# A change to a kernel

A Trainium2 kernel in raw Bass. Each change is traced through the code before it is run; then its result is given, and at the end why.

## The kernel

This version passes the check below. Parts that the changes do not touch are left out, as marked.

~~~python
import concourse.bass as bass
from concourse import mybir
from contextlib import ExitStack
class Count:
    def __init__(self, sem, per, base=0):
        self.sem, self.per, self.base = sem, per, base
    def at(self, g, k):
        return g * self.per + k + self.base
def metaformer_block(nc, x, W_in, conv_w, conv_b, dt_bias, A_log, D, ln_g, ln_b, W_out,
                     gate_w, gate_b, W1, b1, W2, b2, out):
    f32, f32r, bf16 = mybir.dt.float32, mybir.dt.float32r, mybir.dt.bfloat16
    ALU, ACT, AX = mybir.AluOpType, mybir.ActivationFunctionType, mybir.AxisListType
    B, C, HH, WW = x.shape
    DI = W_out.shape[1]
    NH = A_log.shape[0]
    HD = DI // NH
    NS = (conv_w.shape[0] - DI) // 2
    E, _, F = W1.shape
    L = HH * WW
    GI = 4
    NG = B // GI
    P = 128
    HT = 2 * L
    TJ = HT // P
    NT = 2 * TJ
    TAPS = 9
    PH, PW = HH + 2, WW + 2
    BC = 2 * NS
    OW = C + 1
    PARTS = 3
    x_v = x.rearrange("(g q b) c h w -> g q c b (h w)", q=2, b=2)
    out_v = out.rearrange("(g q b) c h w -> g q c b (h w)", q=2, b=2)
    cw_v = conv_w.rearrange("o a kh kw -> o (a kh kw)")
    def column(v):
        return v.rearrange("(n a) -> n a", a=1)
    def rows(v, n):
        return v.rearrange("(a n) -> a n", a=1).broadcast_to([n, v.shape[0]])
    ctx = ExitStack()
    with ctx:
        def sb(name, shape, dt=f32):
            return ctx.enter_context(nc.sbuf_tensor(name, shape, dt))
        def sem(name):
            return ctx.enter_context(nc.semaphore(name))
        def count(name, per, base=0):
            return Count(sem(name), per, base)
        ident = sb("ident", [P, P])
        identb = sb("identb", [P, P], bf16)
        identr = sb("identr", [P, 3 * P], f32r)
        centring = sb("centring", [P, P])
        wx_raw = sb("wx_raw", [P, C])
# ... lines 51 to 62 left out
        w1_raw = sb("w1_raw", [P, E, F])
        w2 = sb("w2", [F, E, C])
        b1_raw = sb("b1_raw", [E, F])
        b2_raw = sb("b2_raw", [PARTS * E, C])
        gw = sb("gw", [P, E])
        gb = sb("gb", [P, E])
        tapw = sb("tapw", [P, TAPS + 1, C])
# ... lines 70 to 81 left out
        w1h = sb("w1h", [P, E, F], f32r)
        w1l = sb("w1l", [P, E, F], f32r)
        b1T = sb("b1T", [F, E])
        b2p = sb("b2p", [P, PARTS, C], bf16)
        b2f = sb("b2f", [PARTS * E, 2, C])
        selc = sb("selc", [P, 2, E])
        sel = sb("sel", [P, E, P], bf16)
        rank = sb("rank", [P, E])
        halves = sb("halves", [P, NT])
        xin = sb("xin", [P, HT])
# ... lines 92 to 136 left out
        pe_ = sb("pe_", [P, NT, E])
# ... lines 138 to 141 left out
        o1 = sb("o1", [P, NT, E])
        lg2 = sb("lg2", [P, NT, E])
        o2 = sb("o2", [P, NT, E])
        cw = sb("cw", [P, NT, E])
        cr = sb("cr", [P, 2, NT, E])
        cwp = sb("cwp", [P, NT, P], bf16)
        cwT = sb("cwT", [P, 2, HT], bf16)
        bst = [sb(f"bst{q}", [P, HT], f32r) for q in range(2)]
        bcw = sb("bcw", [P, 2, HT], bf16)
        hid = [sb(f"hid{k}", [P, 2, HT]) for k in range(2)]
        hw = [sb(f"hw{k}", [P, 2, HT]) for k in range(2)]
        ost = sb("ost", [P, HT])
        pf = ctx.enter_context(nc.psum_tensor("pf", [P, 4, HT], f32))
        ph = [ctx.enter_context(nc.psum_tensor(f"ph{q}", [P, HT], f32)) for q in range(2)]
        pc = ctx.enter_context(nc.psum_tensor("pc", [P, HT], f32))
        pa = ctx.enter_context(nc.psum_tensor("pa", [P, HT], f32))
# ... lines 158 to 160 left out
        d_exp = sem("d_exp")
        d_wbd = sem("d_wbd")
        d_dt = sem("d_dt")
        MIX, CONV, EXP = 5, 1 + 2 * GI, 6 + PARTS
        POOL_ALL, ACT_ALL = 19 + E, 9
        i_pool = sem("i_pool")
        i_dve = sem("i_dve")
        i_pe = sem("i_pe")
# ... lines 169 to 174 left out
        CENTRE = (0, 2)
# ... lines 176 to 202 left out
        o_pow = count("o_pow", 1)
        fst_in = [count(f"fst_in{q}", 1) for q in range(2)]
        gate_ps = count("gate_ps", 1)
        rt = count("rt", 25)
        rt_tanh = count("rt_tanh", 1)
        cw_t = count("cw_t", 1)
        cwT_in = count("cwT_in", 1)
        bst_in = count("bst_in", 2)
        bcw_in = count("bcw_in", 1)
        opened = count("opened", 1)
        hid_ps = count("hid_ps", 2 * E)
        hid_in = count("hid_in", 2 * E, 1)
        cwb = count("cwb", 2 * E)
        hw_in = count("hw_in", 2 * E, 1)
        done = count("done", E, 1)
        ost_in = count("ost_in", 1, 1)
        PLAN = [("router", "residual"), ("mixer", "turn"), ("back", 0), ("back", 1), ("mixer", "keep"),
# ... lines 220 to 229 left out
        BUSY = {"norm1": 2, "low1": 2, "centre2": 4, "var2": 3, "norm2": 3, "low2": 2, "route": 2, "z": 4,
                "busy0": 3, "busy1": 5, "busy2": 1, "busy3": 5, "busy4": 2, "busy5": 5}
        PROLOGUE = [("mixer", "turn"), ("mixer", "keep"), ("mixer", "var1"), ("setup", "tapsa"),
# ... lines 233 to 251 left out
        EPILOGUE = [("back", 0), ("back", 1), ("router", "residual"), ("back", 2), ("router", "sum"),
# ... lines 253 to 257 left out
        def run(eng, front, back, end, setup=lambda step: None):
            for part, step in PROLOGUE:
                if part == "setup":
                    setup(step)
                else:
                    front(step, 1 if part == "mixer1" else 0)
            end(None, 0)
            with eng.Fori(0, NG - 2) as i:
                for part, step in PLAN:
                    if part == "back":
                        back(step // 2, step % 2, i)
                    else:
                        front(step, i + 1 if part == "router" else i + 2)
                end(i, i + 1)
            for part, step in EPILOGUE:
                if part == "back":
                    back(step // 2, step % 2, NG - 2)
                else:
                    front(step, NG - 1)
            end(NG - 2, NG - 1)
            for u in range(2 * E):
                back(u // 2, u % 2, NG - 1)
            end(NG - 1, None)
        def mixer_bank(k, grp):
            return ph[k][:] if isinstance(grp, int) and grp == 1 else pf[:, 2 + k, :]
        def later(eng, c, grp, k):
            if not (isinstance(grp, int) and grp == 0):
                eng.wait_ge(c.sem, c.at(grp - 1, k))
        def first(grp):
            return isinstance(grp, int) and grp == 0
        def interior(t):
            return t[:, :, 1:1 + HH, 1:1 + WW]
        block = ctx.enter_context(nc.Block())
        @block.sync
        def _(sp):
            sp.sem_inc(x_out.sem, 1)
            def load(grp):
                later(sp, turned, grp, 2)
                for q in range(2):
                    sp.dma_start(xin[C * q:C * q + C, :].rearrange("c (b l) -> c b l", b=2),
                                 x_v[grp, q]).then_inc(x_in.sem, 16)
            load(0)
            sp.dma_start(wx_raw[:], W_in[DI:2 * DI, :]).then_inc(d_proj, 16)
            sp.dma_start(cw_x[:], cw_v[0:DI, :]).then_inc(d_proj, 16)
            sp.dma_start(wz_raw[:], W_in[0:DI, :]).then_inc(d_proj, 16)
            sp.wait_ge(i_pool, 1)
            sp.dma_start(wbd_raw[0:BC + NH, :, :],
                         W_in[2 * DI:2 * DI + BC + NH, :].unsqueeze(1).broadcast_to([BC + NH, 2, C])).then_inc(d_wbd, 16)
            sp.dma_start(dtb[:], rows(dt_bias, P)).then_inc(d_dt, 16)
            sp.dma_start(alog[:], rows(A_log, P)).then_inc(d_dt, 16)
            for i in range(GI):
                sp.dma_start(cw_bc[BC * i:BC * i + BC, :], cw_v[DI:DI + BC, :]).then_inc(d_bc, 16)
            for i in range(GI):
                sp.dma_start(cb_bc[BC * i:BC * i + BC, :], column(conv_b)[DI:DI + BC, :]).then_inc(d_bc, 16)
            sp.dma_start(cb_x[:], column(conv_b)[0:DI, :]).then_inc(d_bc, 16)
            sp.dma_start(wo_raw[:], W_out).then_inc(d_mix, 16)
            sp.dma_start(lng[:], rows(ln_g, C)).then_inc(d_mix, 16)
            sp.dma_start(lnb[:], column(ln_b)).then_inc(d_mix, 16)
            sp.dma_start(dskip[:], column(D).unsqueeze(1).broadcast_to([NH, HD, 1])).then_inc(d_mix, 16)
            sp.dma_start(b1_raw[:], b1).then_inc(d_mix, 16)
            load(1)
            sp.dma_start(gb[:], rows(gate_b, P)).then_inc(d_exp, 16)
            for r in range(2):
                sp.dma_start(gw[C * r:C * r + C, :], gate_w).then_inc(d_exp, 16)
            for r in range(2):
                sp.dma_start(w1_raw[C * r:C * r + C, :, :], W1.rearrange("e c f -> c e f")).then_inc(d_exp, 16)
            for r in range(PARTS):
                sp.dma_start(b2_raw[E * r:E * r + E, :], b2).then_inc(d_exp, 16)
            sp.dma_start(w2[:], W2.rearrange("e f c -> f e c")).then_inc(d_exp, 16)
            with sp.Fori(0, NG - 2) as i:
                load(i + 2)
            sp.wait_ge(x_out.sem, x_out.at(NG - 1, 32))
        @block.gpsimd
        def _(pool):
            pool.memset(wbd_raw[:], 0.0).then_inc(i_pool, 1)
            pool.memset(ident[:], 0.0).then_inc(i_pool, 1)
            pool.wait_ge(i_pool, 2)
            pool.affine_select(out=ident[:], in_=ident[:], compare_op=ALU.not_equal, fill=1.0, base=0,
                               pattern=[[-1, P]], channel_multiplier=1).then_inc(i_pool, 1)
            pool.memset(halves[:], -0.5).then_inc(i_pool, 1)
            pool.memset(centring[:], 0.0).then_inc(i_pool, 1)
            pool.wait_ge(i_pool, 5)
            for r in range(P // C):
                pool.memset(centring[C * r:C * r + C, C * r:C * r + C], -1.0 / C).then_inc(i_pool, 1)
            pool.wait_ge(i_pool, 7)
            pool.tensor_tensor(centring[:], centring[:], ident[:], ALU.add).then_inc(i_pool, 1)
            pool.memset(identr[:].bitcast(f32), 0.0).then_inc(i_pool, 1)
            pool.wait_ge(i_pool, 9)
            pool.tensor_copy(identr[:, P:2 * P], ident[:]).then_inc(i_pool, 1)
            pool.memset(pad[0][:].bitcast(f32), 0.0).then_inc(i_pool, 1)
            pool.memset(pad[1][:].bitcast(f32), 0.0).then_inc(i_pool, 1)
            pool.memset(bcp[:], 0.0).then_inc(i_pool, 1)
            pool.memset(bT[:], 0.0).then_inc(i_pool, 1)
            pool.memset(kv[:], 0.0).then_inc(i_pool, 1)
            def setup(step):
                if step == "low":
                    pool.memset(cwp[:], 0.0).then_inc(i_pool, 1)
                    pool.memset(b2p[:], 0.0).then_inc(i_pool, 1)
                    pool.memset(ones[:], 1.0 / DI).then_inc(i_pool, 1)
                    for e in range(E):
                        pool.memset(rank[:, e:e + 1], float(E - e)).then_inc(i_pool, 1)
                    pool.tensor_copy(identb[:], ident[:]).then_inc(i_pool, 1)
            def power(n, grp):
                pool.wait_ge(ln_dve[n].sem, ln_dve[n].at(grp, CENTRE[n] + 2))
                pool.tensor_tensor(ln[n]["r"][:], ln[n]["ve"][:], halves[:], ALU.pow).then_inc(ln_pow[n].sem, 1)
            def front(step, grp):
                if step == "var1":
                    power(0, grp)
                elif step == "var2":
                    power(1, grp)
                elif step == "xpc":
                    pool.wait_ge(kept.sem, kept.at(grp, 1))
                    if first(grp):
                        pool.wait_ge(i_act, ACT_ALL - 1)
                    later(pool, o_dve, grp, 6)
                    pool.tensor_tensor(xpc[:], xtok[:], c0[:].unsqueeze(1).broadcast_to([P, NT, C]),
                                       ALU.add).then_inc(xpc_in.sem, 1)
                elif step == "output1":
                    pool.wait_ge(o_dve.sem, o_dve.at(grp, 4))
                    pool.tensor_tensor(gr[:], ge[:].rearrange("p j q -> p (j q)"), halves[:],
                                       ALU.pow).then_inc(o_pow.sem, 1)
            run(pool, front, lambda e, q, grp: None, lambda grp, nxt: None, setup)
        @block.scalar
        def _(act):
            act.sem_inc(hid_in.sem, 1)
            act.sem_inc(ost_in.sem, 1)
            def setup(step):
                if step == "taps_in":
                    for n, bank in ((1, ph[1]), (3, pa)):
                        act.wait_ge(i_pe, n + 1)
                        act.activation(wT[:, n].rearrange("p s t o -> p (s t o)"), bank[:],
                                       ACT.Copy).then_inc(i_act, 1)
                    act.wait_ge(i_pe, 6)
                    act.activation(wbd[:], pf[:, 1, 0:2 * BC], ACT.Copy).then_inc(i_act, 1)
                elif step == "alog":
                    act.wait_ge(d_dt, 16 * 2)
                    act.activation(expA[:], alog[:], ACT.Exp).then_inc(i_act, 1)
                elif step == "norm_t":
                    act.wait_ge(i_pe, 7)
                    act.activation(wo[:, 0:C], pf[:, 0, 0:C], ACT.Copy).then_inc(i_act, 1)
                    act.activation(woT[:], pf[:, 0, C:2 * C], ACT.Copy).then_inc(i_act, 1)
                    act.activation(b1T[:], pf[:, 0, 2 * C:2 * C + E], ACT.Copy).then_inc(i_act, 1)
                elif step == "c0":
                    act.wait_ge(i_pe, 8)
                    act.activation(c0[:], pa[:, 0:C], ACT.Copy).then_inc(i_act, 1)
                elif step == "experts":
                    act.wait_ge(d_exp, 16 * EXP)
                    act.activation(w1h[:], w1_raw[:], ACT.Copy).then_inc(i_act, 1)
            def high(n, grp):
                act.wait_ge(ln_dve[n].sem, ln_dve[n].at(grp, CENTRE[n] + 3))
                later(act, split[n], grp, 2)
                act.activation(ln[n]["hl"][:, :, 0, :], ln[n]["xn"][:], ACT.Copy)\
                   .then_inc(ln_high[n].sem, 1)
            def silu(k, out_, bank, bias, grp):
                act.wait_ge(zx.sem, zx.at(grp, k))
                later(act, y_dve, grp, 4)
                if k == 1 and first(grp):
                    act.wait_ge(d_bc, 16 * CONV)
                act.activation(out_, bank, ACT.Silu, bias=bias).then_inc(zx_up.sem, 1)
            def states(q, grp):
                act.wait_ge(kv_ps.sem, kv_ps.at(grp, 1))
                later(act, y_ps, grp, 2)
                for i in (2 * q, 2 * q + 1):
                    rws = slice(BC * i, BC * i + BC)
                    act.activation(kv[rws, i, :], mixer_bank(0, grp)[rws, 0:DI], ACT.Copy).then_inc(kv_in.sem, 1)
            def gated(q, grp):
                act.wait_ge(y_dve.sem, y_dve.at(grp, 2 * q + 2))
                later(act, o_ps, grp, 2)
                act.activation(gsq[:, q, :], g[:, q, :], ACT.Square).then_inc(gsq_in.sem, 1)
# ... lines 427 to 480 left out
            def back(e, q, grp):
                n = 2 * e + q
                act.wait_ge(hid_ps.sem, hid_ps.at(grp, n + 1))
                act.wait_ge(hw_in.sem, hw_in.at(grp, max(n - 3, 0)))
                act.activation(hid[e % 2][:, q, :], ph[q][:], ACT.Gelu, bias=b1T[:, e:e + 1]).then_inc(hid_in.sem, 1)
            def end(grp, nxt):
                if nxt is not None:
                    for q in range(2):
                        if grp is not None:
                            act.wait_ge(hid_ps.sem, hid_ps.at(grp, 2 * E))
                        act.wait_ge(fst_in[q].sem, fst_in[q].at(nxt, 1))
                        act.activation(bst[q][:], fst[q][:].bitcast(f32), ACT.Copy).then_inc(bst_in.sem, 1)
                if grp is not None:
                    act.wait_ge(done.sem, done.at(grp, E))
                    act.wait_ge(x_out.sem, x_out.at(grp, 0))
                    act.activation(ost[:], pa[:], ACT.Copy).then_inc(ost_in.sem, 1)
                    act.wait_ge(ost_in.sem, ost_in.at(grp, 1))
                    for q in range(2):
                        act.dma_start(out_v[grp, q],
                                      ost[C * q:C * q + C, :].rearrange("c (b l) -> c b l", b=2)).then_inc(x_out.sem, 16)
            run(act, front, back, end, setup)
        @block.vector
        def _(dve):
            dve.sem_inc(hw_in.sem, 1)
            def bcast(t, n):
                return t.unsqueeze(2).broadcast_to([P, t.shape[1], n])
            def setup(step):
                if step in ("tapsa", "tapsb"):
                    dve.wait_ge(d_proj, 16 * 3)
                    for t in range(4) if step == "tapsa" else range(4, TAPS):
                        dve.tensor_scalar(tapw[:, t, :], wx_raw[:], cw_x[:, t:t + 1], None, ALU.mult).then_inc(i_dve, 1)
                    if step == "tapsa":
                        return
                    dve.tensor_copy(tapw[:, TAPS, :], wz_raw[:]).then_inc(i_dve, 1)
                    dve.wait_ge(i_dve, 10)
                    for r in range(2):
                        dve.tensor_copy(taps_h[:, :, r, :], tapw[:]).then_inc(i_dve, 1)
                elif step == "low":
                    dve.wait_ge(i_dve, 12)
                    for r in range(2):
                        dve.tensor_tensor(taps_l[:, :, r, :], tapw[:], taps_h[:, :, r, :].bitcast(f32),
                                          ALU.subtract)\
                           .then_inc(i_dve, 1)
                elif step == "taps_in":
                    for n, bank in ((0, ph[0][:]), (2, pc[:]), (4, pf[:, 0, :])):
                        dve.wait_ge(i_pe, n + 1)
                        dve.tensor_copy(wT[:, n].rearrange("p s t o -> p (s t o)"),
                                        bank).then_inc(i_dve, 1)
                elif step == "norm":
                    dve.wait_ge(d_mix, 16 * MIX)
                    dve.tensor_tensor(wg[:], wo_raw[:], lng[:], ALU.mult).then_inc(i_dve, 1)
                    dve.wait_ge(i_dve, 18)
                    dve.reduce_sum(wgs[:], wg[:], axis=AX.X).then_inc(i_dve, 1)
                    dve.wait_ge(i_dve, 19)
                    dve.scalar_tensor_tensor(out=wgc[:], in0=wgs[:, 0:1].broadcast_to([C, DI]), scalar=-1.0 / DI,
                                             in1=wg[:], op0=ALU.mult, op1=ALU.add).then_inc(i_dve, 1)
                    dve.tensor_copy(lnbB[:], lnb[:, 0:1].broadcast_to([DI, P])).then_inc(i_dve, 1)
                    dve.memset(wo[:, C:OW], 1.0 / DI).then_inc(i_dve, 1)
                elif step == "experts":
                    dve.wait_ge(i_pool, POOL_ALL)
                    dve.tensor_tensor(selc[:, 0], ident[:, 0:E], ident[:, E:2 * E], ALU.add).then_inc(i_dve, 1)
                    dve.wait_ge(i_dve, 23)
                    dve.tensor_tensor(selc[:, 1], selc[:, 0], ident[:, 2 * E:3 * E], ALU.add).then_inc(i_dve, 1)
                    dve.wait_ge(i_dve, 24)
                    dve.tensor_copy(sel[:], selc[:, 1].unsqueeze(2).broadcast_to([P, E, P])).then_inc(i_dve, 1)
                    dve.wait_ge(d_exp, 16 * EXP)
                    dve.wait_ge(i_act, 9)
                    dve.tensor_tensor(w1l[:], w1_raw[:], w1h[:].bitcast(f32), ALU.subtract).then_inc(i_dve, 1)
                    R = PARTS * E
                    dve.tensor_copy(b2p[0:R, 0, :], b2_raw[:]).then_inc(i_dve, 1)
                    dve.wait_ge(i_dve, 27)
                    dve.tensor_tensor(b2f[:, 0], b2_raw[:], b2p[0:R, 0, :], ALU.subtract).then_inc(i_dve, 1)
                    dve.wait_ge(i_dve, 28)
                    dve.tensor_copy(b2p[0:R, 1, :], b2f[:, 0]).then_inc(i_dve, 1)
                    dve.wait_ge(i_dve, 29)
                    dve.tensor_tensor(b2f[:, 1], b2f[:, 0], b2p[0:R, 1, :], ALU.subtract).then_inc(i_dve, 1)
                    dve.wait_ge(i_dve, 30)
                    dve.tensor_copy(b2p[0:R, 2, :], b2f[:, 1]).then_inc(i_dve, 1)
            def centre2(grp):
                t, c, src = ln[1], ln_dve[1], x2[:]
                dve.reduce_sum(t["s1"][:], src, axis=AX.X).then_inc(c.sem, 1)
                later(dve, ln_sq[1], grp, 1)
                dve.wait_ge(c.sem, c.at(grp, 1))
                dve.scalar_tensor_tensor(out=t["xc"][:], in0=bcast(t["s1"][:], C), scalar=-1.0 / C, in1=src,
                                         op0=ALU.mult, op1=ALU.add).then_inc(c.sem, 1)
            def variance(n, grp):
                t, c = ln[n], ln_dve[n]
                dve.wait_ge(ln_sq[n].sem, ln_sq[n].at(grp, 1))
                dve.reduce_sum(t["s2"][:], t["sq"][:], axis=AX.X).then_inc(c.sem, 1)
                dve.wait_ge(c.sem, c.at(grp, CENTRE[n] + 1))
                dve.tensor_scalar(t["ve"][:], t["s2"][:], 1.0 / C, 1e-6 if n == 0 else 1e-5,
                                  ALU.mult, ALU.add).then_inc(c.sem, 1)
            def normalise(n, grp):
                t, c = ln[n], ln_dve[n]
                dve.wait_ge(ln_pow[n].sem, ln_pow[n].at(grp, 1))
                xc = t["xc"][:] if n else mixer_bank(0, grp).rearrange("p (t c) -> p t c", c=C)
                dve.tensor_tensor(t["xn"][:], xc, bcast(t["r"][:], C), ALU.mult).then_inc(c.sem, 1)
            def low(n, grp):
                t, c = ln[n], ln_dve[n]
                dve.wait_ge(ln_high[n].sem, ln_high[n].at(grp, 1))
                dve.tensor_tensor(t["hl"][:, :, 1, :], t["xn"][:], t["hl"][:, :, 0, :].bitcast(f32),
                                  ALU.subtract).then_inc(c.sem, 1)
            def convolve(row, grp):
                if row == 0:
# ... lines 585 to 599 left out
                def after(k):
                    dve.wait_ge(c.sem, c.at(grp, k))
                def term(k, m):
                    after(6 + k)
                    dve.scalar_tensor_tensor(out=dtp[:], in0=dtp[:], scalar=1.0 / m, in1=dtq[:],
                                             op0=ALU.add, op1=ALU.mult).then_inc(c.sem, 1)
# ... lines 606 to 635 left out
                def after(k):
                    dve.wait_ge(rt.sem, rt.at(grp, k))
# ... lines 638 to 651 left out
            def route1(grp):
                def after(k):
                    dve.wait_ge(rt.sem, rt.at(grp, k))
# ... lines 655 to 659 left out
                dve.scalar_tensor_tensor(out=lg2[:], in0=o1[:], scalar=-1e30, in1=ld[:],
                                         op0=ALU.mult, op1=ALU.add).then_inc(rt.sem, 1)
                after(8)
                dve.scalar_tensor_tensor(out=pe_[:], in0=th[:], scalar=1.0, in1=td[:],
                                         op0=ALU.add, op1=ALU.mult).then_inc(rt.sem, 1)
                after(9)
                dve.reduce_max(m1[:], lg2[:], axis=AX.X).then_inc(rt.sem, 1)
                after(10)
                dve.reduce_sum(ps_[:], pe_[:], axis=AX.X).then_inc(rt.sem, 1)
                after(11)
                dve.tensor_tensor(lg2[:], lg2[:], bcast(m1[:], E), ALU.subtract).then_inc(rt.sem, 1)
                after(12)
                dve.reciprocal(pr[:], ps_[:]).then_inc(rt.sem, 1)
            def route2(grp):
                rankB = rank[:].unsqueeze(1).broadcast_to([P, NT, E])
                def after(k):
                    dve.wait_ge(rt.sem, rt.at(grp, k))
                after(13)
                dve.scalar_tensor_tensor(out=k1[:], in0=lg2[:], scalar=0.0, in1=rankB,
                                         op0=ALU.is_ge, op1=ALU.mult).then_inc(rt.sem, 1)
                after(14)
                dve.tensor_tensor(pe_[:], pe_[:], bcast(pr[:], E), ALU.mult).then_inc(rt.sem, 1)
                after(15)
                dve.reduce_max(kk[:], k1[:], axis=AX.X).then_inc(rt.sem, 1)
                after(17)
                dve.tensor_tensor(o2[:], k1[:], bcast(kk[:], E), ALU.is_equal).then_inc(rt.sem, 1)
                after(18)
                dve.tensor_tensor(o1[:], o1[:], o2[:], ALU.add).then_inc(rt.sem, 1)
                after(19)
                dve.tensor_tensor(cw[:], pe_[:], o1[:], ALU.mult).then_inc(rt.sem, 1)
                after(20)
                if first(grp):
                    dve.wait_ge(i_pool, POOL_ALL)
                dve.tensor_copy(cwp[:, :, 0:E], cw[:]).then_inc(rt.sem, 1)
                after(21)
                dve.tensor_tensor(cr[:, 0], cw[:], cwp[:, :, 0:E], ALU.subtract).then_inc(rt.sem, 1)
                after(22)
                dve.tensor_copy(cwp[:, :, E:2 * E], cr[:, 0]).then_inc(rt.sem, 1)
                after(23)
                dve.tensor_tensor(cr[:, 1], cr[:, 0], cwp[:, :, E:2 * E], ALU.subtract).then_inc(rt.sem, 1)
                after(24)
                dve.tensor_copy(cwp[:, :, 2 * E:3 * E], cr[:, 1]).then_inc(rt.sem, 1)
            def tokens(q, grp):
                dve.wait_ge(dt_dve.sem, dt_dve.at(grp, 16))
                dve.wait_ge(xs_t.sem, xs_t.at(grp, q + 1))
                later(dve, kv_ps, grp, 1)
                dve.tensor_tensor(
                    v[:, q].rearrange("p j (h d) -> p (j h) d", d=HD),
                    mixer_bank(1 - q, grp).rearrange("p (n d) -> p n d", d=HD),
                    dA[:, 4 * q:4 * q + 4, :].rearrange("p a h -> p (a h)").unsqueeze(2)
                    .broadcast_to([P, TJ * NH, HD]), ALU.mult).then_inc(v_in.sem, 1)
            def states(q, grp):
                dve.wait_ge(y_ps.sem, y_ps.at(grp, q + 1))
                dve.scalar_tensor_tensor(out=gy[:, q, :], in0=xs[:, q, :], scalar=dskip[:, 0:1],
                                         in1=mixer_bank(1 - q, grp),
                                         op0=ALU.mult, op1=ALU.add).then_inc(y_dve.sem, 1)
                dve.wait_ge(y_dve.sem, y_dve.at(grp, 2 * q + 1))
                dve.wait_ge(zx_up.sem, zx_up.at(grp, q + 3))
                later(dve, o_ps, grp, 2)
                dve.tensor_tensor(g[:, q, :], gy[:, q, :], sz[:, q, :], ALU.mult).then_inc(y_dve.sem, 1)
            def front(step, grp):
                if step == "var1":
# ... lines 722 to 745 left out
                elif step == "bdt":
# ... lines 747 to 749 left out
                    dve.tensor_tensor(dtv[:].rearrange("p (i t) h -> p t i h", t=2),
                                      mixer_bank(0, grp)[:, 0:L].rearrange("p (t i n) -> p t i n", t=2,
                                                                           i=GI)[:, :, :, 0:NH],
                                      dtb[:].unsqueeze(1).unsqueeze(1).broadcast_to([P, 2, GI, NH]),
                                      ALU.add).then_inc(dt_dve.sem, 1)
                    dve.wait_ge(dt_dve.sem, dt_dve.at(grp, 1))
                    later(dve, dt_exp, grp, 1)
                    dve.scalar_tensor_tensor(out=dta[:], in0=dtv[:], scalar=-1.0, in1=dtv[:], op0=ALU.mult,
                                             op1=ALU.max).then_inc(dt_dve.sem, 1)
                elif step == "split2":
                    dve.wait_ge(split[1].sem, split[1].at(grp, 2))
                    later(dve, bst_in, grp, 2)
                    dve.tensor_copy(fst[1][:], pf[:, 1, :]).then_inc(fst_in[1].sem, 1)
                elif step in ("conv0", "conv1", "conv2"):
                    convolve(int(step[-1]), grp)
# ... lines 765 to 776 left out
                elif step == "states1":
                    states(1, grp)
                elif step == "weights":
                    later(dve, bcw_in, grp, 1)
                    dve.wait_ge(cw_t.sem, cw_t.at(grp, 1))
                    dve.tensor_copy(cwT[:].rearrange("p q t -> p (q t)"), pf[:, 1, :].bitcast(bf16)).then_inc(cwT_in.sem, 1)
                elif step == "output1":
                    dve.wait_ge(o_ps.sem, o_ps.at(grp, 2))
                    c = o_dve
# ... lines 786 to 788 left out
                    dve.wait_ge(c.sem, c.at(grp, 1))
                    dve.tensor_tensor(gmm[:], gm[:], gm[:], ALU.mult).then_inc(c.sem, 1)
                    dve.wait_ge(c.sem, c.at(grp, 2))
                    dve.tensor_tensor(gv[:], square, gmm[:], ALU.subtract).then_inc(c.sem, 1)
                    dve.wait_ge(c.sem, c.at(grp, 3))
                    dve.tensor_scalar(ge[:], gv[:], 0.0, 1e-5, ALU.max, ALU.add).then_inc(c.sem, 1)
                elif step == "residual":
                    c = o_dve
# ... lines 797 to 804 left out
                elif step == "sum":
# ... lines 806 to 808 left out
                    later(dve, opened, grp, 1)
                    dve.tensor_tensor(x2[:], xo[:], xpc[:], ALU.add).then_inc(c.sem, 1)
                elif step == "centre2":
                    dve.wait_ge(o_dve.sem, o_dve.at(grp, 6))
                    centre2(grp)
            def back(e, q, grp):
                n = 2 * e + q + 1
                dve.wait_ge(hid_in.sem, hid_in.at(grp, n))
                dve.wait_ge(cwb.sem, cwb.at(grp, n))
                dve.wait_ge(done.sem, done.at(grp, max(e - 1, 0)))
                dve.tensor_tensor(hw[e % 2][:, q, :], hid[e % 2][:, q, :], pc[:], ALU.mult).then_inc(hw_in.sem, 1)
            def end(grp, nxt):
                if nxt is not None:
                    if grp is not None:
                        dve.wait_ge(cwb.sem, cwb.at(grp, 2 * E))
                    dve.wait_ge(cwT_in.sem, cwT_in.at(nxt, 1))
                    dve.tensor_copy(bcw[:], cwT[:]).then_inc(bcw_in.sem, 1)
            run(dve, front, back, end, setup)
        @block.tensor
        def _(pe):
            pe.sem_inc(done.sem, 1)
            pe.wait_ge(i_pool, 8)
            def stay_busy(step, bank):
                for k in range(BUSY[step]):
                    pe.matmul(bank, wT[:, 0, 0, 0, :], wT[:, 4].rearrange("p s t o -> p (s t o)"),
                              start=True, stop=True)
            def transpose_pair(bank, k, first_, second):
                pe.matmul(bank[:, P * k:P * k + 2 * P], first_, identr[:, P:3 * P], start=True, stop=False)
                return pe.matmul(bank[:, P * k:P * k + 2 * P], second, identr[:, 0:2 * P], start=False, stop=True)
            def setup(step):
                banks = (ph[0][:], ph[1][:], pc[:], pa[:], pf[:, 0, :])
                if step in ("tapsb", "low"):
                    part = 0 if step == "tapsb" else 1
                    pe.wait_ge(i_pool, 10)
                    pe.wait_ge(i_dve, 12 + 2 * part)
                    for n in range(5):
                        ins = transpose_pair(banks[n], 2 * part,
                                             *((taps_h, taps_l)[part][:, 2 * n + k].rearrange("p r c -> p (r c)")
                                               for k in range(2)))
                        if part == 1:
                            ins.then_inc(i_pe, 1)
                    if part == 1:
                        pe.wait_ge(d_wbd, 16)
                        pe.transpose(pf[:, 1, 0:2 * BC], wbd_raw[:].rearrange("o r c -> o (r c)"),
                                     ident[0:2 * BC, 0:2 * BC]).then_inc(i_pe, 1)
                elif step in BUSY:
                    pe.wait_ge(i_dve, 17)
                    pe.wait_ge(i_act, 3 if step in ("busy0", "busy1") else ACT_ALL - 1)
                    stay_busy(step, pa[:])
                elif step == "norm_t":
                    pe.wait_ge(i_dve, 20)
                    pe.transpose(pf[:, 0, 0:C], wgc[:], ident[0:C, 0:C])
                    pe.transpose(pf[:, 0, C:2 * C], wo_raw[:], ident[0:C, 0:C])
                    pe.transpose(pf[:, 0, 2 * C:2 * C + E], b1_raw[:], ident[0:E, 0:E]).then_inc(i_pe, 1)
                elif step == "c0":
                    pe.wait_ge(i_dve, 22)
                    pe.wait_ge(i_act, ACT_ALL - 2)
                    pe.matmul(pa[:, 0:C], lnbB[:], woT[:], start=True, stop=True).then_inc(i_pe, 1)
            def tokens(q, grp):
                for j in range(TJ):
                    ins = pe.transpose(mixer_bank(1 - q, grp)[:, P * j:P * j + P], xs[:, q, P * j:P * j + P], ident[:])
                ins.then_inc(xs_t.sem, 1)
            def output_of_states(q, grp):
                for i in (2 * q, 2 * q + 1):
                    ins = pe.matmul(mixer_bank(1 - q, grp)[:, L * (i % 2):L * (i % 2) + L], kv[:, i, :], bc[:],
                                    start=True, stop=True)
                ins.then_inc(y_ps.sem, 1)
            def project_x(q, row, grp):
                for t in range(3 * row, 3 * row + 3):
                    for s in range(2):
                        ins = pe.matmul(mixer_bank(1 - q, grp), wT[:, t // 2, s, t % 2, :],
                                        pad[q][:, :, t // 3:t // 3 + HH, t % 3:t % 3 + WW],
                                        start=(t == 0 and s == 0), stop=(t == TAPS - 1 and s == 1))
                if row == 2:
                    ins.then_inc(zx.sem, 1)
            def project_z(q, grp):
                for s in range(2):
                    ins = pe.matmul(mixer_bank(1 - q, grp), wT[:, TAPS // 2, s, TAPS % 2, :], interior(pad[q]),
                                    start=(s == 0), stop=(s == 1))
                ins.then_inc(zx.sem, 1)
            def parts(n, banks, grp):
                pe.wait_ge(ln_dve[n].sem, ln_dve[n].at(grp, CENTRE[n] + 4))
                for q in range(2):
                    for j in (0, 2):
                        ins = transpose_pair(banks[q], j, *(ln[n]["hl"][:, 2 * k + q].rearrange("p r c -> p (r c)")
                                                            for k in (j, j + 1)))
                    ins.then_inc(split[n].sem, 1)
# ... lines 896 to 909 left out
            def front(step, grp):
# ... lines 911 to 983 left out
                elif step in ("output0", "output1"):
                    if first(grp):
                        pe.wait_ge(i_act, ACT_ALL - 1)
                        pe.wait_ge(i_pool, POOL_ALL)
                    later(pe, cwT_in, grp, 1)
                    q = int(step[-1])
# ... lines 990 to 1006 left out
                    ins.then_inc(gate_ps.sem, 1)
                elif step == "weights":
                    pe.wait_ge(rt.sem, rt.at(grp, rt.per))
                    for q in range(2):
                        for j in range(TJ):
                            ins = pe.transpose(pf[:, 1, :].bitcast(bf16)[:, HT * q + P * j:HT * q + P * j + P],
                                               cwp[:, 2 * j + q, :], identb[:])
                    ins.then_inc(cw_t.sem, 1)
            def open_output(grp):
                pe.wait_ge(ost_in.sem, ost_in.at(grp, 0))
                for s in range(PARTS):
                    for q in range(2):
                        pe.matmul(pa[C * q:C * q + C, :], b2p[:, s, :], bcw[:, q, :], start=(s == 0), stop=False)
                for j in range(TJ):
                    for q in range(2):
                        ins = pe.matmul(pa[C * q:C * q + C, P * j:P * j + P], x2[:, 2 * j + q, :], ident[:],
                                        start=False, stop=False)
                ins.then_inc(opened.sem, 1)
            def add(e, grp):
                for q in range(2):
                    pe.wait_ge(hw_in.sem, hw_in.at(grp, 2 * e + q + 1))
                for q in range(2):
                    ins = pe.matmul(pa[C * q:C * q + C, :], w2[:, e, :], hw[e % 2][:, q, :], start=False,
                                    stop=(e == E - 1))
                ins.then_inc(done.sem, 1)
            def back(e, q, grp):
                n = 2 * e + q
                if q == 0:
                    for h in range(2):
                        if e == 0:
                            pe.wait_ge(bst_in.sem, bst_in.at(grp, h + 1))
                        pe.wait_ge(hid_in.sem, hid_in.at(grp, max(n + h - 1, 0)))
                        pe.matmul(ph[h][:], w1h[:, e, :], bst[h][:], start=True, stop=False)
                        pe.matmul(ph[h][:], w1l[:, e, :], bst[h][:], start=False, stop=True).then_inc(hid_ps.sem, 1)
                elif e > 0:
                    add(e - 1, grp)
                if n == 0:
                    pe.wait_ge(bcw_in.sem, bcw_in.at(grp, 1))
                pe.wait_ge(hw_in.sem, hw_in.at(grp, n))
                pe.matmul(pc[:], sel[:, e, :], bcw[:, q, :], start=True, stop=True).then_inc(cwb.sem, 1)
                if n == 0:
                    open_output(grp)
            def end(grp, nxt):
                if grp is not None:
                    add(E - 1, grp)
                else:
                    pe.wait_ge(y_dve.sem, y_dve.at(1, 3))
                    pe.wait_ge(i_dve, 31)
                    pe.wait_ge(i_act, ACT_ALL)
            run(pe, front, back, end, setup)
_INS = ["x", "L0_conv_W_in", "L0_conv_conv_w", "L0_conv_conv_b", "L0_conv_dt_bias", "L0_conv_A_log", "L0_conv_D",
        "L0_conv_ln_g", "L0_conv_ln_b", "L0_conv_W_out", "L0_ffn_gate_w", "L0_ffn_gate_b", "L0_ffn_W1", "L0_ffn_b1",
        "L0_ffn_W2", "L0_ffn_b2"]
def kernel(**inputs):
# ... lines 1061 to 1066 left out
    for name in _INS:
        a = _np.ascontiguousarray(inputs[name])
        arrays[f"in_{name}_dram"] = a
        args.append(nc.dram_tensor(f"in_{name}_dram", a.shape, _mybir.dt.from_np(a.dtype), kind="ExternalInput").ap())
    shape = inputs["x"].shape
    out = nc.dram_tensor("out_0_dram", shape, _mybir.dt.float32, kind="ExternalOutput").ap()
# ... lines 1073 to 1076 left out
~~~

## The check

Each version is built for the chip and then run in the instruction-level simulator with its race detector on. The run must end, and the outputs must be finite and agree with the reference within bounds. A version can fail by a data race, a semaphore race, a deadlock, NaN or inf, wrong values, a read of memory that it has not written, or a refusal by the build. The simulator fills memory that was never written with NaN and refuses most reads of bytes that still belong to an earlier tile.

## Change 1, to the kernel above

~~~diff
--- before.py
+++ after.py
@@ -27,7 +27,7 @@
     PH, PW = HH + 2, WW + 2
     BC = 2 * NS
     OW = C + 1
-    PARTS = 3
+    ROWS = E * 2 * TJ
     x_v = x.rearrange("(g q b) c h w -> g q c b (h w)", q=2, b=2)
     out_v = out.rearrange("(g q b) c h w -> g q c b (h w)", q=2, b=2)
     cw_v = conv_w.rearrange("o a kh kw -> o (a kh kw)")
@@ -44,7 +44,6 @@
         def count(name, per, base=0):
             return Count(sem(name), per, base)
         ident = sb("ident", [P, P])
-        identb = sb("identb", [P, P], bf16)
         identr = sb("identr", [P, 3 * P], f32r)
         centring = sb("centring", [P, P])
         wx_raw = sb("wx_raw", [P, C])
@@ -63,7 +62,7 @@
         w1_raw = sb("w1_raw", [P, E, F])
         w2 = sb("w2", [F, E, C])
         b1_raw = sb("b1_raw", [E, F])
-        b2_raw = sb("b2_raw", [PARTS * E, C])
+        b2s = sb("b2s", [E, C])
         gw = sb("gw", [P, E])
         gb = sb("gb", [P, E])
         tapw = sb("tapw", [P, TAPS + 1, C])
@@ -82,10 +81,6 @@
         w1h = sb("w1h", [P, E, F], f32r)
         w1l = sb("w1l", [P, E, F], f32r)
         b1T = sb("b1T", [F, E])
-        b2p = sb("b2p", [P, PARTS, C], bf16)
-        b2f = sb("b2f", [PARTS * E, 2, C])
-        selc = sb("selc", [P, 2, E])
-        sel = sb("sel", [P, E, P], bf16)
         rank = sb("rank", [P, E])
         halves = sb("halves", [P, NT])
         xin = sb("xin", [P, HT])
@@ -142,12 +137,13 @@
         o1 = sb("o1", [P, NT, E])
         lg2 = sb("lg2", [P, NT, E])
         o2 = sb("o2", [P, NT, E])
-        cw = sb("cw", [P, NT, E])
-        cr = sb("cr", [P, 2, NT, E])
-        cwp = sb("cwp", [P, NT, P], bf16)
-        cwT = sb("cwT", [P, 2, HT], bf16)
+        cw = sb("cw", [P, 2 * E, 2, TJ])
+        cws = sb("cws", [ROWS, P])
         bst = [sb(f"bst{q}", [P, HT], f32r) for q in range(2)]
-        bcw = sb("bcw", [P, 2, HT], bf16)
+        cwe = sb("cwe", [E, 2 * HT])
+        cwb = sb("cwb", [P, E, 2 * HT])
+        cwd = nc.dram_tensor("cwd", [ROWS, P], f32, kind="Internal").ap()
+        cwd_v = cwd.rearrange("(e n) t -> e (n t)", e=E)
         hid = [sb(f"hid{k}", [P, 2, HT]) for k in range(2)]
         hw = [sb(f"hw{k}", [P, 2, HT]) for k in range(2)]
         ost = sb("ost", [P, HT])
@@ -161,8 +157,8 @@
         d_exp = sem("d_exp")
         d_wbd = sem("d_wbd")
         d_dt = sem("d_dt")
-        MIX, CONV, EXP = 5, 1 + 2 * GI, 6 + PARTS
-        POOL_ALL, ACT_ALL = 19 + E, 9
+        MIX, CONV, EXP = 5, 1 + 2 * GI, 7
+        POOL_ALL, ACT_ALL = 17 + E, 9
         i_pool = sem("i_pool")
         i_dve = sem("i_dve")
         i_pe = sem("i_pe")
@@ -203,16 +199,17 @@
         o_pow = count("o_pow", 1)
         fst_in = [count(f"fst_in{q}", 1) for q in range(2)]
         gate_ps = count("gate_ps", 1)
-        rt = count("rt", 25)
+        rt = count("rt", 20)
         rt_tanh = count("rt_tanh", 1)
         cw_t = count("cw_t", 1)
         cwT_in = count("cwT_in", 1)
         bst_in = count("bst_in", 2)
-        bcw_in = count("bcw_in", 1)
+        d_cwd = count("d_cwd", 16)
+        d_cwe = count("d_cwe", 16)
+        d_cwb = [count(f"d_cwb{e}", 16) for e in range(E)]
         opened = count("opened", 1)
         hid_ps = count("hid_ps", 2 * E)
         hid_in = count("hid_in", 2 * E, 1)
-        cwb = count("cwb", 2 * E)
         hw_in = count("hw_in", 2 * E, 1)
         done = count("done", E, 1)
         ost_in = count("ost_in", 1, 1)
@@ -321,11 +318,25 @@
                 sp.dma_start(gw[C * r:C * r + C, :], gate_w).then_inc(d_exp, 16)
             for r in range(2):
                 sp.dma_start(w1_raw[C * r:C * r + C, :, :], W1.rearrange("e c f -> c e f")).then_inc(d_exp, 16)
-            for r in range(PARTS):
-                sp.dma_start(b2_raw[E * r:E * r + E, :], b2).then_inc(d_exp, 16)
+            sp.dma_start(b2s[:], b2).then_inc(d_exp, 16)
             sp.dma_start(w2[:], W2.rearrange("e f c -> f e c")).then_inc(d_exp, 16)
+            def weights(grp):
+                sp.wait_ge(cwT_in.sem, cwT_in.at(grp, 1))
+                later(sp, d_cwe, grp, 16)
+                for e in range(E):
+                    later(sp, d_cwb[e], grp, 16)
+                sp.dma_start(cwd, cws[:]).then_inc(d_cwd.sem, 16)
+                sp.wait_ge(d_cwd.sem, d_cwd.at(grp, 16))
+                later(sp, opened, grp, 1)
+                sp.dma_start(cwe[:], cwd_v).then_inc(d_cwe.sem, 16)
+                for e in range(E):
+                    later(sp, hw_in, grp, 2 * e + 2)
+                    sp.dma_start(cwb[:, e, :], cwd_v[e:e + 1, :].broadcast_to([P, 2 * HT])).then_inc(d_cwb[e].sem, 16)
+            weights(0)
             with sp.Fori(0, NG - 2) as i:
                 load(i + 2)
+                weights(i + 1)
+            weights(NG - 1)
             sp.wait_ge(x_out.sem, x_out.at(NG - 1, 32))
         @block.gpsimd
         def _(pool):
@@ -351,12 +362,10 @@
             pool.memset(kv[:], 0.0).then_inc(i_pool, 1)
             def setup(step):
                 if step == "low":
-                    pool.memset(cwp[:], 0.0).then_inc(i_pool, 1)
-                    pool.memset(b2p[:], 0.0).then_inc(i_pool, 1)
+                    pool.memset(cw[:, E:], 0.0).then_inc(i_pool, 1)
                     pool.memset(ones[:], 1.0 / DI).then_inc(i_pool, 1)
                     for e in range(E):
                         pool.memset(rank[:, e:e + 1], float(E - e)).then_inc(i_pool, 1)
-                    pool.tensor_copy(identb[:], ident[:]).then_inc(i_pool, 1)
             def power(n, grp):
                 pool.wait_ge(ln_dve[n].sem, ln_dve[n].at(grp, CENTRE[n] + 2))
                 pool.tensor_tensor(ln[n]["r"][:], ln[n]["ve"][:], halves[:], ALU.pow).then_inc(ln_pow[n].sem, 1)
@@ -538,24 +547,9 @@
                     dve.memset(wo[:, C:OW], 1.0 / DI).then_inc(i_dve, 1)
                 elif step == "experts":
                     dve.wait_ge(i_pool, POOL_ALL)
-                    dve.tensor_tensor(selc[:, 0], ident[:, 0:E], ident[:, E:2 * E], ALU.add).then_inc(i_dve, 1)
-                    dve.wait_ge(i_dve, 23)
-                    dve.tensor_tensor(selc[:, 1], selc[:, 0], ident[:, 2 * E:3 * E], ALU.add).then_inc(i_dve, 1)
-                    dve.wait_ge(i_dve, 24)
-                    dve.tensor_copy(sel[:], selc[:, 1].unsqueeze(2).broadcast_to([P, E, P])).then_inc(i_dve, 1)
                     dve.wait_ge(d_exp, 16 * EXP)
                     dve.wait_ge(i_act, 9)
                     dve.tensor_tensor(w1l[:], w1_raw[:], w1h[:].bitcast(f32), ALU.subtract).then_inc(i_dve, 1)
-                    R = PARTS * E
-                    dve.tensor_copy(b2p[0:R, 0, :], b2_raw[:]).then_inc(i_dve, 1)
-                    dve.wait_ge(i_dve, 27)
-                    dve.tensor_tensor(b2f[:, 0], b2_raw[:], b2p[0:R, 0, :], ALU.subtract).then_inc(i_dve, 1)
-                    dve.wait_ge(i_dve, 28)
-                    dve.tensor_copy(b2p[0:R, 1, :], b2f[:, 0]).then_inc(i_dve, 1)
-                    dve.wait_ge(i_dve, 29)
-                    dve.tensor_tensor(b2f[:, 1], b2f[:, 0], b2p[0:R, 1, :], ALU.subtract).then_inc(i_dve, 1)
-                    dve.wait_ge(i_dve, 30)
-                    dve.tensor_copy(b2p[0:R, 2, :], b2f[:, 1]).then_inc(i_dve, 1)
             def centre2(grp):
                 t, c, src = ln[1], ln_dve[1], x2[:]
                 dve.reduce_sum(t["s1"][:], src, axis=AX.X).then_inc(c.sem, 1)
@@ -686,19 +680,8 @@
                 after(18)
                 dve.tensor_tensor(o1[:], o1[:], o2[:], ALU.add).then_inc(rt.sem, 1)
                 after(19)
-                dve.tensor_tensor(cw[:], pe_[:], o1[:], ALU.mult).then_inc(rt.sem, 1)
-                after(20)
-                if first(grp):
-                    dve.wait_ge(i_pool, POOL_ALL)
-                dve.tensor_copy(cwp[:, :, 0:E], cw[:]).then_inc(rt.sem, 1)
-                after(21)
-                dve.tensor_tensor(cr[:, 0], cw[:], cwp[:, :, 0:E], ALU.subtract).then_inc(rt.sem, 1)
-                after(22)
-                dve.tensor_copy(cwp[:, :, E:2 * E], cr[:, 0]).then_inc(rt.sem, 1)
-                after(23)
-                dve.tensor_tensor(cr[:, 1], cr[:, 0], cwp[:, :, E:2 * E], ALU.subtract).then_inc(rt.sem, 1)
-                after(24)
-                dve.tensor_copy(cwp[:, :, 2 * E:3 * E], cr[:, 1]).then_inc(rt.sem, 1)
+                dve.tensor_tensor(cw[:, 0:E].rearrange("p e q j -> p j q e"), pe_[:].rearrange("p (j q) e -> p j q e", q=2),
+                                  o1[:].rearrange("p (j q) e -> p j q e", q=2), ALU.mult).then_inc(rt.sem, 1)
             def tokens(q, grp):
                 dve.wait_ge(dt_dve.sem, dt_dve.at(grp, 16))
                 dve.wait_ge(xs_t.sem, xs_t.at(grp, q + 1))
@@ -777,9 +760,9 @@
                 elif step == "states1":
                     states(1, grp)
                 elif step == "weights":
-                    later(dve, bcw_in, grp, 1)
+                    later(dve, d_cwd, grp, 16)
                     dve.wait_ge(cw_t.sem, cw_t.at(grp, 1))
-                    dve.tensor_copy(cwT[:].rearrange("p q t -> p (q t)"), pf[:, 1, :].bitcast(bf16)).then_inc(cwT_in.sem, 1)
+                    dve.tensor_copy(cws[:], pf[0:ROWS, 1, 0:P]).then_inc(cwT_in.sem, 1)
                 elif step == "output1":
                     dve.wait_ge(o_ps.sem, o_ps.at(grp, 2))
                     c = o_dve
@@ -814,16 +797,12 @@
             def back(e, q, grp):
                 n = 2 * e + q + 1
                 dve.wait_ge(hid_in.sem, hid_in.at(grp, n))
-                dve.wait_ge(cwb.sem, cwb.at(grp, n))
+                if q == 0:
+                    dve.wait_ge(d_cwb[e].sem, d_cwb[e].at(grp, 16))
                 dve.wait_ge(done.sem, done.at(grp, max(e - 1, 0)))
-                dve.tensor_tensor(hw[e % 2][:, q, :], hid[e % 2][:, q, :], pc[:], ALU.mult).then_inc(hw_in.sem, 1)
-            def end(grp, nxt):
-                if nxt is not None:
-                    if grp is not None:
-                        dve.wait_ge(cwb.sem, cwb.at(grp, 2 * E))
-                    dve.wait_ge(cwT_in.sem, cwT_in.at(nxt, 1))
-                    dve.tensor_copy(bcw[:], cwT[:]).then_inc(bcw_in.sem, 1)
-            run(dve, front, back, end, setup)
+                dve.tensor_tensor(hw[e % 2][:, q, :], hid[e % 2][:, q, :], cwb[:, e, HT * q:HT * q + HT],
+                                  ALU.mult).then_inc(hw_in.sem, 1)
+            run(dve, front, back, lambda grp, nxt: None, setup)
         @block.tensor
         def _(pe):
             pe.sem_inc(done.sem, 1)
@@ -1007,16 +986,13 @@
                     ins.then_inc(gate_ps.sem, 1)
                 elif step == "weights":
                     pe.wait_ge(rt.sem, rt.at(grp, rt.per))
-                    for q in range(2):
-                        for j in range(TJ):
-                            ins = pe.transpose(pf[:, 1, :].bitcast(bf16)[:, HT * q + P * j:HT * q + P * j + P],
-                                               cwp[:, 2 * j + q, :], identb[:])
-                    ins.then_inc(cw_t.sem, 1)
+                    pe.transpose(pf[:, 1, 0:P], cw[:].rearrange("p e q j -> p (e q j)"),
+                                 ident[:]).then_inc(cw_t.sem, 1)
             def open_output(grp):
                 pe.wait_ge(ost_in.sem, ost_in.at(grp, 0))
-                for s in range(PARTS):
-                    for q in range(2):
-                        pe.matmul(pa[C * q:C * q + C, :], b2p[:, s, :], bcw[:, q, :], start=(s == 0), stop=False)
+                pe.wait_ge(d_cwe.sem, d_cwe.at(grp, 16))
+                for q in range(2):
+                    pe.matmul(pa[C * q:C * q + C, :], b2s[:], cwe[:, HT * q:HT * q + HT], start=True, stop=False)
                 for j in range(TJ):
                     for q in range(2):
                         ins = pe.matmul(pa[C * q:C * q + C, P * j:P * j + P], x2[:, 2 * j + q, :], ident[:],
@@ -1041,17 +1017,13 @@
                 elif e > 0:
                     add(e - 1, grp)
                 if n == 0:
-                    pe.wait_ge(bcw_in.sem, bcw_in.at(grp, 1))
-                pe.wait_ge(hw_in.sem, hw_in.at(grp, n))
-                pe.matmul(pc[:], sel[:, e, :], bcw[:, q, :], start=True, stop=True).then_inc(cwb.sem, 1)
-                if n == 0:
                     open_output(grp)
             def end(grp, nxt):
                 if grp is not None:
                     add(E - 1, grp)
                 else:
                     pe.wait_ge(y_dve.sem, y_dve.at(1, 3))
-                    pe.wait_ge(i_dve, 31)
+                    pe.wait_ge(i_dve, 23)
                     pe.wait_ge(i_act, ACT_ALL)
             run(pe, front, back, end, setup)
 _INS = ["x", "L0_conv_W_in", "L0_conv_conv_w", "L0_conv_conv_b", "L0_conv_dt_bias", "L0_conv_A_log", "L0_conv_D",
~~~

### Trace

1. The diff in order.
 - `PARTS` goes and `ROWS = E * 2 * TJ` comes.
 - Tensors `identb`, `b2_raw`, `b2p`, `b2f`, `selc`, `sel`, `cr`, `cwp`, `cwT` and `bcw` go. `b2s`, `cws`, `cwe`, SBUF `cwb` and DRAM `cwd` come, and `cw` is reshaped.
 - `EXP`, `POOL_ALL` and `rt` change.
 - Counts `bcw_in` and `cwb` go; `d_cwd`, `d_cwe` and `d_cwb[e]` come.
 - SP gains `weights(grp)`.
 - Pool loses three instructions and gains `memset(cw[:, E:])`.
 - DVE loses the bf16 splits, its `end` and one `i_pool` wait. `hw` now multiplies by SBUF `cwb`.
 - PE makes one fp32 transpose into `pf[:,1,0:P]`, one bias matmul per q, and no broadcast matmul into `pc`. `i_dve` 31 becomes 23.

2. Shapes. `pa` of `HT` fp32 values is a matmul output, so it fits one 2 KiB bank. With HT=512, L=256, TJ=4 and NT=8. `cw` holds 2E·2·4=16E columns. The transpose against the 128-wide `ident` into 128 output partitions needs 16E=128, so E=8 and ROWS=64. E is set by input shapes that are not printed; the doubling to `2 * E` only makes sense as padding to 128. Under E=8 every shape agrees.

3. Setup counts.
 - Pool: wbd 1, ident 2, select 3, halves 4, centring 5, blocks 7, add 8, identr 9, copy 10, pads 12, bcp, bT, kv 15, cw 16, ones 17, rank 17+E. This equals `POOL_ALL`.
 - `d_exp`: gb 1, gw 3, w1 5, b2s 6, w2 7. This equals `EXP`.
 - `i_dve`: taps 10, taps_h 12, low 14, taps_in 17, norm 22, `w1l` 23. PE waits for 23, which comes after DVE's `d_exp` wait, so `b2s`, `w2` and `w1l` are all covered before the first `back`.

4. Does `rt` of 20 match? `after(9)` precedes `reduce_max(m1, lg2)`, so the `lg2` write is increment 9. Then pe_ 10, m1 11, ps_ 12, lg2 13, pr 14, k1 15, pe_ 16, kk 17, o2 18, o1 19. The new product waits `after(19)` and is increment 20. The old chain ended at 25 by the same count. Earlier increments lie in left-out lines, but the passing numbering fixes them.

5. Operand layout. `pe_` index is 2j+q, viewed as `p j q e`. The output view `p e q j -> p j q e` has the same [128,4,2,8] shape. Three free dimensions already appear in the `dtv` add, which cannot be merged either. Column 8e+4q+j becomes row 8e+4q+j of the transpose. `cwd_v` makes expert e a row of 1024 values with position 512q+128j+t. The old transposes put `cwp[:, 2j+q]` at HT·q+P·j, the same token order.

6. The removed `i_pool` wait: who orders the memset of `cw[:, E:]` before PE reads it? PE runs `output0` for group 0 with `pe.wait_ge(i_pool, POOL_ALL)`. The outputs feed `o_ps`, which DVE needs before the residual and routing of that group, so this wait precedes PE's `weights` step. It closes the NaN question. `rank` was already read before the removed wait, and DVE's wait on `o_ps` carries that same pool order.

7. `pf` bank 1. PE writes it after `rt` is full, and DVE reads after `cw_t`. The copy still increments `cwT_in`, and PE's `later(pe, cwT_in, grp, 1)` at the output steps remains. `cw` is rewritten only after DVE itself waited on `cw_t` of the earlier group. The transpose and copy are fp32 throughout, and DVE's reading of PSUM is legal.

8. `cws` and `cwd`. SP waits `cwT_in.at(g,1)` before storing. The wait on `d_cwd` at 16(g+1) comes before any load from `cwd`. The Trainium skill's DMA page says a dependent DMA must wait for the full completion semaphore of the first, and this wait does that. For g=1 the store also waits `d_cwe`≥16 and every `d_cwb[e]`≥16, so group 0's reads of DRAM are over. DVE rewrites `cws` after `later(dve, d_cwd, grp, 16)`. Each DMA semaphore has one DMA in flight, so partial increments of two cannot mix.

9. `cwe` is overwritten after `opened` of g-1. PE's bias matmuls precede that increment on its in-order queue. For `cwb[:, e]`, `hw_in.at(g-1, 2e+2)` = 16(g-1)+2e+3. The counter starts at 1, and the second half of expert e brings it to exactly that value. At e=0, g=1 this is 3; at e=7 it is 17. DVE reads both halves after `d_cwb[e].at(grp,16)`; q=1 follows q=0 on one queue.

10. Can SP block the loads it now shares? SP order is load 0, load 1, weights 0, load 2, weights 1, load 3, and so on. Weights 0 needs `cwT_in` 1 from the prologue, which uses only groups 0 and 1. Load 2 is needed in iteration 0. Weights 1 needs the router of group 1 and the backs of group 0, both in iteration 0; these backs need only weights 0. Load 3 is needed in iteration 1, after DVE finished those backs. A middle trip repeats this shifted by one. The last, weights(NG-1), needs the epilogue's router and the NG-2 backs, whose coefficients came from weights(NG-2). No cycle appears. The loop range gives weights 1 to NG-2, so every group is served once.

11. Waits lost with the `pc` matmul. `pe.wait_ge(hw_in, n)` protected `pc`, which is no longer written there. `ph[h]` keeps its `hid_in` wait, `hid` keeps `hw_in` at n-3, and `hw[e%2]` keeps `done` at e-1. `add` still waits on `hw_in`. Does `open_output` still see a finished `x2` without `bcw_in`? PE waited for the group's full `rt`, later in DVE's dependent chain than `x2`, so it does. `pa` keeps its `ost_in` wait.

12. Bias matmul: `b2s` [8,64] against `cwe` [8,512], both fp32 from partition 0, output 64 partitions at 0 or 64. `start=True` per q clears two quadrants each. The PSUM page says clearing is per bank and written quadrant, so the halves do not disturb each other, and the identity matmuls then accumulate.

13. Space. `cwb` adds 32 KiB and `cwe` 4 KiB; about 10 KiB goes. The total cannot be formed from the printed lines, but the visible tensors other than `cwb` are at most 4 KiB each, which leaves room under about 208 KiB. Ten new semaphores replace two. The left-out parts of `busy`, `front` and `kernel` are not judged.

14. Weighing: no fault was found. The riskiest new access is the broadcast DMA overwriting `cwb[:, e]` while DVE may still multiply by it, closed by `later(sp, hw_in, grp, 2 * e + 2)`. The remaining doubt is E and total space. The forecast is a pass.

Verdict before the run: it passes the check (chance of passing: 85 in 100).

### Result

The version passed the check. It also gave the right result on a Trainium2 chip.

## Why change 1 passed

A near version failed with a semaphore race:

~~~text
SemaphoreRace: DVE (I-1466) waits for semaphore $159 d_cwb >= 272, which can be met by SP (I-144) (incremented it to 272) and also by SP (I-172) (incremented it to 384): on hardware the wait may pass after either.
~~~

From that version to this one (the hunks that bear on the fault; 5 others are left out):

~~~diff
--- before.py
+++ after.py
@@ -207,5 +207,5 @@
         d_cwd = count("d_cwd", 16)
         d_cwe = count("d_cwe", 16)
-        d_cwb = count("d_cwb", 16 * E)
+        d_cwb = [count(f"d_cwb{e}", 16) for e in range(E)]
         opened = count("opened", 1)
         hid_ps = count("hid_ps", 2 * E)
@@ -324,5 +324,6 @@
                 sp.wait_ge(cwT_in.sem, cwT_in.at(grp, 1))
                 later(sp, d_cwe, grp, 16)
-                later(sp, d_cwb, grp, 16 * E)
+                for e in range(E):
+                    later(sp, d_cwb[e], grp, 16)
                 sp.dma_start(cwd, cws[:]).then_inc(d_cwd.sem, 16)
                 sp.wait_ge(d_cwd.sem, d_cwd.at(grp, 16))
@@ -331,5 +332,5 @@
                 for e in range(E):
                     later(sp, hw_in, grp, 2 * e + 2)
-                    sp.dma_start(cwb[:, e, :], cwd_v[e:e + 1, :].broadcast_to([P, 2 * HT])).then_inc(d_cwb.sem, 16)
+                    sp.dma_start(cwb[:, e, :], cwd_v[e:e + 1, :].broadcast_to([P, 2 * HT])).then_inc(d_cwb[e].sem, 16)
             weights(0)
             with sp.Fori(0, NG - 2) as i:
@@ -797,5 +799,5 @@
                 dve.wait_ge(hid_in.sem, hid_in.at(grp, n))
                 if q == 0:
-                    dve.wait_ge(d_cwb.sem, d_cwb.at(grp, 16 * e + 16))
+                    dve.wait_ge(d_cwb[e].sem, d_cwb[e].at(grp, 16))
                 dve.wait_ge(done.sem, done.at(grp, max(e - 1, 0)))
                 dve.tensor_tensor(hw[e % 2][:, q, :], hid[e % 2][:, q, :], cwb[:, e, HT * q:HT * q + HT],
~~~

The easiest place to break is the wait by which DVE learns that expert e's broadcast has landed. SP issues E such DMAs per group with no wait on one another's completion. `d_cwb = [count(f"d_cwb{e}", 16) for e in range(E)]` and `.then_inc(d_cwb[e].sem, 16)` give each its own semaphore. DVE's `d_cwb[e].at(grp, 16)` can therefore be met only by that group's DMA for e. The next group's DMA for e is issued only after `later(sp, hw_in, grp, 2 * e + 2)`, when DVE has passed that wait and read both halves.

The near version had one `d_cwb` with 16 * E per group. With E = 8, 272 = 2·128 + 16 is the wait for group 2, expert 0, and 384 = 3·128 is group 2's last broadcast. The message says the wait may pass after either increment.

The deciding rule is in the Trainium skill's DMA page: a DMA's increment of 16 arrives in parts from engines that finish independently, so two DMAs in flight on one semaphore can fill each other's count. It asks for one semaphore per in-flight slot. The message reports the same hazard. The near version on a chip: not run. The changed version gave the right result there.

The trace in hindsight. The forecast was right. Step 8 decided it: "Each DMA semaphore has one DMA in flight, so partial increments of two cannot mix" holds for `d_cwd`, `d_cwe` and every `d_cwb[e]`. Step 9 supplies the `hw_in` order across groups, though step 14 ranked the overwrite of `cwb` above the semaphore question. Recounted and agreeing: 17+E, 23, 20, 16(g-1)+2e+3 with 3 and 17, and 10 semaphores for 2. Step 2 inferred E = 8; the near message's 272 and 384 bear it out. Step 4 leaned on left-out `route` increments, step 10 on a partly unseen `PLAN`, and step 13 guessed at space. The pass settles the doubts about E and space.

To carry over. When a change issues several DMAs without waits between them and a consumer waits for each separately, check that each has its own semaphore, and that the next round's DMA on it is issued only after the consumer has passed its wait or after the increments which that wait counts have arrived.
